# A change to a kernel

A Trainium2 kernel in raw Bass. Each change is traced through the code before it is run; then its result is given, and at the end why.

## The inputs

From the reference program:

~~~python
kernel_name = 'mk_flamingo_gated_d2_seqx_r4_5016f5'
~~~

The reference program's inputs, by name, type and shape:

~~~text
x: float32 [8, 256, 512]
ctx_2048: float32 [8, 256, 512]
g_xattn: float32 [2]
g_ffn: float32 [2]
L0_xattn_Wh: float32 [4, 128, 128]
L0_xattn_wg_w: float32 [512, 512]
L0_xattn_wo_w: float32 [512, 512]
L0_xattn_gn_gamma: float32 [512]
L0_xattn_gn_beta: float32 [512]
L0_ffn_W_up: float32 [512, 512]
L0_ffn_W_down: float32 [512, 512]
L0_ffn_W_gate: float32 [8, 512]
L0_ffn_W_expert: float32 [512, 512]
L1_ffn_w_gate: float32 [512, 64]
L1_ffn_w_shared_up: float32 [512, 256]
L1_ffn_w_shared_down: float32 [128, 512]
L1_ffn_w_up: float32 [64, 512, 128]
L1_ffn_w_down: float32 [64, 64, 512]
~~~

## The kernel

This version passes the check below. Parts that the changes do not touch are left out, as marked.

~~~python
from contextlib import ExitStack
import numpy as np
import concourse.bass as bass
from concourse import mybir
F32 = mybir.dt.float32
BF16 = mybir.dt.bfloat16
U32 = mybir.dt.uint32
ALU = mybir.AluOpType
ACT = mybir.ActivationFunctionType
AX = mybir.AxisListType
P = 128
NB, S, D = 8, 256, 512
T = S // P
NT = NB * T
KC = D // P
# ... lines 16 to 18 left out
G = 4
NG = HS // G
E0 = 8
E1, HE, TOPK, CAP = 64, 64, 6, 256
HT = CAP // P
HC = 2 * HT
# ... lines 25 to 42 left out
def build(nc, io, out):
# ... lines 44 to 50 left out
    with ExitStack() as outer:
        def sem(name):
            return outer.enter_context(nc.semaphore(name))
        def sb(name, shape, dt=F32, ctx=outer):
            return ctx.enter_context(nc.sbuf_tensor(name, shape, dt))
# ... lines 56 to 66 left out
        with ExitStack() as mid:
# ... lines 68 to 89 left out
            banks = mid.enter_context(nc.psum_tensor("banks", [P, 2 * KC, D], F32))
# ... lines 91 to 131 left out
def setup_and_scores(nc, io, outer, mid, v):
# ... lines 133 to 136 left out
    sb = lambda n, s, d=F32: mid.enter_context(nc.sbuf_tensor(n, s, d))
    put, banks = v["put"], v["banks"]
    mask = put("mask", [P, T, H0, S], 0)
    cT = [put(f"a_cT{u}", [P, KC, S], 8 + 4 * u) for u in range(2)]
# ... lines 141 to 149 left out
    gates = sb("gates", [P, 4])
# ... lines 151 to 169 left out
    def sync(sp):
# ... lines 171 to 205 left out
        last = NB // 2 - 1
# ... lines 207 to 230 left out
    def scalar(act):
# ... lines 232 to 234 left out
        A = nc.scalar.activation
# ... lines 236 to 260 left out
    def vector(dve):
# ... lines 262 to 268 left out
        with dve.Fori(0, NB // 2) as i:
            for u in range(2):
# ... lines 271 to 273 left out
                for t in range(T):
                    last = nc.vector.bn_stats(st[:, t, :], xin[u][:, t, :])
                link(last, chain, base)
                for t in range(T):
                    last = nc.vector.bn_aggr(mv[:, t, :], st[:, t, :])
# ... lines 279 to 282 left out
                for t in range(T):
                    last = nc.vector.tensor_scalar(xn[u][:, t, :], xin[u][:, t, :], mv[:, t, 0:1], rstd[:, t:t + 1], ALU.subtract, ALU.mult)
# ... lines 285 to 304 left out
    def tensor(pe):
        mm = nc.tensor.matmul
# ... lines 307 to 309 left out
        for h in range(H0):
            last = mm(pX[:, h * P:(h + 1) * P], whT[:, h, :], whT[:, h, :], start=True, stop=True)
        last.then_inc(gram_mm, 1)
# ... lines 313 to 317 left out
        def turn(i, u, c):
            pe.wait_ge(xn_ok, at(i, c))
            for t in range(T):
                for k in range(KC):
                    last = nc.tensor.transpose(pX[:, k * S + t * P:k * S + (t + 1) * P], xn[u][:, t, k * P:(k + 1) * P], ident[:, :])
            last.then_inc(xT_mm, 1)
        def values(i, u):
# ... lines 325 to 328 left out
            for t in range(T):
                for h in range(H0):
                    last = mm(pY[:, t * D + h * P:t * D + (h + 1) * P], cT[u][:, h, t * P:(t + 1) * P], wh[:, h, :], start=True, stop=True)
            last.then_inc(v_mm, 1)
        def queries(i, u):
            pe.wait_ge(xT_ok, at(i, u))
            for h in range(H0):
                last = mm(pX[:, h * S:(h + 1) * S], gram[:, h, :], xnT[u][:, h, :], start=True, stop=True)
            last.then_inc(q_mm, 1)
        def scores(i, u):
            for h in range(H0):
                mm(pS[h // 2][:, (h % 2) * S:(h % 2 + 1) * S], cT[u][:, h, 0:P], qT[:, h, :], start=False, stop=False, skip_group_check=True)
                last = mm(pS[2][:, h * P:(h + 1) * P], cT[u][:, h, P:S], qT[:, h, P:S], start=False, stop=False, skip_group_check=True)
            last.then_inc(cT_free, 1)
# ... lines 343 to 360 left out
        for k in range(3):
            last = mm(pS[k][:, :], zeros[:, 0:P], zeros[:, :], start=False, stop=True, skip_group_check=True)
        last.then_inc(s_mm, 1)
# ... lines 364 to 366 left out
R.x0+3 T.S2+1 T.V7+2 T.Z1+2 T.A1+2 R.acc+2 T.add1+2 T.cT+1 F.next+0 F.gateB+0 T.S3+1 T.P0+1 R.stats+2 F.x1a+0 R.keep+2 T.S4+1 T.M0+1 F.x1b+0 T.Q0+1
R.turnA+2 R.norm+2 F.stats2+0 R.turnB+2 F.norm2+0 T.Q1+1 T.V0+1 F.turn2A+0 F.turn2B+0 R.gates+2 T.S5+1 R.top+2 F.best+0 F.mix+0 R.x1+3 T.S6+1 F.upA+0
T.S7+1 F.upB+0 T.Q2+1 F.weight+0 T.P1+1 F.expert0+0 F.expert1+0 R.slots+2 T.sum0a+1 R.x2+3 T.M1+1 R.weigh+2 T.Q3+1 F.down0+0 F.keys+0 R.pos+2 R.x3+3
T.Q4+1 F.down1+0 T.Q5+1 T.sum0b+1 T.sum0c+1 T.V1+1 T.V2+1 F.stats3+0 T.Z0+1 T.V3+1 F.norm3+0 T.A0+1 T.Q6+1
""".split()]
STEPS = 7
ENDING = [(u.split("/")[0], int(u.split("/")[1])) for u in """
F.out0/7 R.x0/4 T.S0/6 F.out1/7 T.sum1a/5 F.stats/7 T.add0/5 T.S1/6 F.norm/7 F.gateA/7 T.Q7/5 T.cT/6 T.sum1b/5 F.turnA/7 T.V4/5 T.sum1c/5 T.V5/5
# ... lines 375 to 386 stand in the diff
LB = NB - 1
LATE = (3, 4, 5, 6)
UPS = tuple(c for c in range(NB) if c not in LATE)
RELEASES = {
    "F.out0": ("n_ok", 2, 1), "F.out1": ("n_ok", 2, 2), "F.turnA": ("yT_ok", 2, 1), "F.turnB": ("yT_ok", 2, 2),
    "F.gateA": ("zT_ok", 2, 1), "F.gateB": ("zT_ok", 2, 2), "F.x1a": ("x1_ok", 2, 1), "F.x1b": ("x1_ok", 2, 2),
    "F.turn2A": ("x2T_ok", 2, 1), "F.turn2B": ("x2T_ok", 2, 2), "F.mix": ("mix_ok", 2, 2),
    "F.upA": ("uT_ok", 2, 1), "F.upB": ("uT_ok", 2, 2), "F.expert0": ("e_ok", 2, 1), "F.expert1": ("e_ok", 2, 2),
# ... lines 395 to 403 stand in the diff
    units = [(name, s - lag) for s in range(STEPS) for name, lag in ORDER if 0 <= s - lag < NB]
    units[units.index(("F.gateA", 0))] = ("G.gateA", 0)
    units[units.index(("F.gateB", 0))] = ("G.gateB", 0)
    units.insert(units.index(("F.out1", 0)) + 1, ("G.second", 0))
    early = {("F.x1b", 0): (("G.out0", 1), ("G.out1", 1)), ("F.weight", 0): (("F.stats", 1), ("F.norm", 1)),
             ("F.norm3", 0): (("F.turnA", 1), ("F.turnB", 1), ("F.gateA", 1))}
    moved = [(f"F.{n}", 1) for n in ("out0", "out1", "stats", "norm", "turnA", "turnB", "gateA")]
    units = [u for unit in units if unit not in moved for u in (unit, *early.get(unit, ()))]
# ... lines 412 to 425 stand in the diff
def quad_holders():
# ... lines 427 to 435 stand in the diff
def nth_norm(b, k):
    return {(0, 3): 4, (1, 1): 3}.get((b, k), 3 * b + k)
def steps(stages):
    assert set(stages) <= {name for name, _ in SCHEDULE}
# ... lines 440 to 442 left out
def main_loop(nc, io, outer, mid, v):
    sem = lambda n: outer.enter_context(nc.semaphore(n))
    sb = lambda n, s, d=F32: mid.enter_context(nc.sbuf_tensor(n, s, d))
# ... lines 446 to 451 left out
    put, banks, at_done, stored, consts_ok = (v[n] for n in "put banks a_done a_stored a_consts".split())
    probs = [put(f"t_probs{k}", [P, G, D], 8 * k) for k in range(NP)]
    key = [put(f"b_key{u}", [P, T, D], 32 + 4 * u) for u in range(2)]
    qry = [put(f"b_qry{u}", [P, T, D], 40 + 4 * u) for u in range(2)]
    xs = [put(f"f_xs{u}", [P, T, D], 48 + 4 * u) for u in range(2)]
    psum0 = put("t_psum", [P, G, D], 56)
    acc = [put(f"r_acc{u}", [P, T, D], 64 + 4 * u) for u in range(2)]
# ... lines 459 to 462 left out
    norm = put("f_norm", [P, T, D], 93)
# ... lines 464 to 466 left out
    cT = put("b_cT", [P, KC, S], 109)
# ... lines 468 to 480 left out
    att = sb("t_att", [P, D])
    nmx = two("t_nmx", [P, KC, G])
    nmr = sb("t_nmr", [P, 2, KC, G])
    nmp = sb("t_nmp", [P, KC, G, HD], BF16)
    mrow = two("t_mrow", [P, D], BF16)
# ... lines 486 to 488 left out
    top = sb("r_top", [P, T, 8])
# ... lines 490 to 495 left out
    slot = sb("r_slot", [P, T, E1])
    etop = sb("r_etop", [P, T, 8])
    sig = sb("r_sig", [P, T, 8])
# ... lines 499 to 508 stand in the diff
    W = {}
    for name in (
            "o_mm", "nT_mm", "gate_mm", "x1_mm", "x2T_mm", "lg_mm", "up_mm", "ex_mm", "dn_mm",
            "s_mm", "mT_mm", "st_mm", "pv_mm", "z_mm",
# ... lines 513 to 515 left out
            "mx_ok", "nmp_ok", "sum_ok", "sums_ok", "att_ok", "x3_ok",
# ... lines 517 to 520 left out
        W[name] = sem("b_" + name)
    last = lambda b, t: b + 1 + t
# ... lines 523 to 536 left out
    def sync(sp):
        def f_keys(b):
            since(sp, W["st_mm"], 8 * (b - 1))
            sp.dma_start(key[b % 2][:, :, :], io["ctx"][b, :, :].rearrange("(t p) d -> p t d", p=P)).then_inc(W[f"key_in{b % 2}"], 16)
        def t_values(b):
            since(sp, W["pv_mm"], 8 * b)
            sp.dma_start(cT[:, :, :], io["ctxT"][b, :, :].rearrange("p (k s) -> p k s", k=KC)).then_inc(W["cT_in"], 16)
# ... lines 544 to 552 left out
        def r_acc(b):
            if b == NB - 2:
                first_pairs()
            sp.wait_ge(W["x3_ok"], 2 * b + 2)
            sp.dma_start(acc_d[b * T:(b + 1) * T, :, :].rearrange("t p d -> p t d"), acc[b % 2][:, :, :]).then_inc(W[f"accst{b % 2}"], 16)
# ... lines 558 to 567 left out
    def gpsimd(pool):
# ... lines 569 to 578 left out
            def stage(b):
                pool.wait_ge(W["f_var"], nth_norm(b, k))
                g_.tensor_tensor(rstdF[:, :], vepsF[:, :], mhalf[:, :], ALU.pow).then_inc(W["f_rstd_ok"], 1)
# ... lines 582 to 585 left out
        def last_rsqrt(t):
            def stage(b):
                pool.wait_ge(W["r_var"], last(b, t))
                g_.tensor_tensor(rstdR[:, t:t + 1], vepsR[:, t:t + 1], mhalf[:, t:t + 1], ALU.pow).then_inc(W["r_rstd_ok"], 1)
            return stage
        def sum_up(g, n):
            s = KC * g + n
            def stage(b):
# ... lines 594 to 597 left out
                if n == 1:
                    since(pool, W["z_mm"], 2 * b + g)
                    first = probs[(s - 1) % NP]
                    if g == 1 and b < LB:
                        pool.wait_ge(W["q_ok"], 2 * b + 4)
                else:
                    pool.wait_ge(W["sum_ok"], 3 * (2 * b + g) + n - 1)
                    first = psum0
                for q in range(G):
                    ins = g_.tensor_tensor(psum0[:, q, :], first[:, q, :], probs[s % NP][:, q, :], ALU.add)
                ins.then_inc(W["sum_ok"], 1)
            return stage
        def add(g):
            def stage(b):
                pool.wait_ge(W["att_ok"], 2 * b + g + 1)
                since(pool, W[f"accst{b % 2}"], 16 * (b // 2))
                g_.tensor_tensor(acc[b % 2][:, g, :], xs[b % 2][:, g, :], att[:, :], ALU.add).then_inc(W["x3_ok"], 1)
            return stage
# ... lines 616 to 619 left out
        def send_rows(n):
            def stage(b):
                if n == 0:
                    pool.wait_ge(W["route_ok"], b + 1)
                    if b == 0:
                        pool.wait_ge(W["xs_zero"], 16 * PAIRS)
                per = T * TOPK // 4
# ... lines 627 to 644 stand in the diff
        def f_affine(half):
            def stage(b):
                if b == 0:
                    act.wait_ge(v["gate_in"], 16 * 3)
                act.wait_ge(W["nT_mm"], 2 * b + half + 1)
                p = halves(bank(f"F.turn{'AB'[half]}", b))
                for j in range(2):
                    k = 2 * half + j
                    done = A(hT[:, k, :], p[:, j, :], ACT.Identity, bias=beta[:, k:k + 1], scale=gamma[:, k:k + 1])
                done.then_inc(W["yT_ok"], 1)
            return stage
        def f_turn2(half):
            def stage(b):
                act.wait_ge(W["x2T_mm"], 2 * b + half + 1)
                A(normT[:, 2 * half:2 * half + 2, :], halves(bank(f"F.turn2{'AB'[half]}", b)), ACT.Copy).then_inc(W["x2T_ok"], 1)
            return stage
        def f_best(b):
            act.wait_ge(W["gap_ok"], b + 1)
            p = halves(bank("F.mix", b))
            for t in range(T):
                done = A(p[:, t, 0:1], m8[:, t, 0:1], ACT.Exp, bias=m8[:, t, 1:2], scale=-1.0)
            done.then_inc(W["egap_ok"], 1)
        def f_up(half):
            def stage(b):
                act.wait_ge(W["up_mm"], 2 * b + half + 1)
                A(hT[:, 2 * half:2 * half + 2, :], halves(bank(f"F.up{'AB'[half]}", b)), ACT.Relu).then_inc(W["uT_ok"], 1)
            return stage
# ... lines 672 to 678 stand in the diff
            def stage(b):
                e = 8 * b + s
                since(act, W["pv_mm"], e - NP + 1)
                before = 2 * b + g - 1
                since(act, W["sum_ok"], 3 * before + (1, 1, 2, 3)[n])
                act.wait_ge(W["st_mm"], e + 1)
                A(probs[s % NP][:, :, :], quad[:, :, :], ACT.Exp, scale=SCALE1).then_inc(W["exp_ok"], 1)
# ... lines 686 to 696 stand in the diff
        def keep(g):
            def stage(b):
                act.wait_ge(W["pv_mm"], 8 * b + 4 * g + 4)
                since(act, W["x3_ok"], 2 * b + g)
                A(att[:, :], pV[:, :], ACT.Copy).then_inc(W["kept_ok"], 1)
            return stage
        def r_turn(half):
            def stage(b):
                act.wait_ge(W["x4T_mm"], 2 * b + half + 1)
                since(act, W["nr_kept"], 16 * b)
                A(normRT[:, 2 * half:2 * half + 2, :], halves(bank(f"R.turn{'AB'[half]}", b)), ACT.Copy).then_inc(W["x4T_ok"], 1)
            return stage
        def r_exps(part):
            def stage(b):
                each, ts, n = tiles(b, part)
                act.wait_ge(W["top_ok"], n)
                A(etop[:, ts, :], top[:, ts, :], ACT.Exp, scale=-1.0).then_inc(W["etop_ok"], 1)
                act.wait_ge(W["etop_ok"], 2 * n - 1)
                A(etop[:, ts, :], etop[:, ts, :], ACT.Identity, bias=ones32[:, 0:1]).then_inc(W["etop_ok"], 1)
            return stage
        def last_turn(t):
            def stage(b):
                act.wait_ge(W["x4T_mm"], 2 * b + t + 1)
                act.wait_ge(W["nr_kept"], 16 * b)
                A(normRT[:, :, t * P:(t + 1) * P], bank(f"L.turn{t}", b)[:, :].rearrange("p (k s) -> p k s", k=KC), ACT.Copy).then_inc(W["x4T_ok"], 1)
# ... lines 722 to 733 left out
        stages = {"F.turnA": f_affine(0), "F.turnB": f_affine(1), "F.turn2A": f_turn2(0), "F.turn2B": f_turn2(1), "F.best": f_best,
                  "F.upA": f_up(0), "F.upB": f_up(1), "T.M0": rows_of(0), "T.M1": rows_of(1), "T.V3": keep(0), "T.V7": keep(1),
                  "R.turnA": r_turn(0), "R.turnB": r_turn(1), "R.pos": r_exps(None),
                  "L.M0": rows_of(0), "L.M1": rows_of(1), "L.V3": keep(0), "L.V7": keep(1)}
# ... lines 738 to 747 left out
        def shared_raw(c):
            def stage(b):
                act.wait_ge(W["su_mm"], c + 1)
                A(raw[c], bank(f"L.up{c}", b)[:, :], ACT.Copy).then_inc(W["raw_ok"], 1)
# ... lines 752 to 756 left out
    def vector(dve):
        V = nc.vector
# ... lines 759 to 766 left out
        def moments(stream, st, mv, veps, ok):
# ... lines 768 to 770 left out
            V.tensor_scalar(veps[:, :], mv[:, :, 1], (GN_EPS if ok == "f_var1" else LN_EPS), None, ALU.add).then_inc(W[ok[:5]], 1)
# ... lines 772 to 785 left out
            def stage(b):
                dve.wait_ge(W["yT_ok"], 2 * b + half + 1)
                dve.wait_ge(W["gate_mm"], 2 * b + half + 1)
                V.scalar_tensor_tensor(out=zT[:, 2 * half:2 * half + 2, :], in0=halves(quad[:, G - 1 - half, :] if b == 0 else bank(f"F.gate{'AB'[half]}", b)), scalar=0.0,
                                       in1=hT[:, 2 * half:2 * half + 2, :], op0=ALU.max, op1=ALU.mult).then_inc(W["zT_ok"], 1)
            return stage
        def f_res1(t):
            def stage(b):
                dve.wait_ge(W["x1_mm"], 2 * b + t + 1)
                if t == 0:
                    dve.wait_ge(W["x_in"], 16 * (b + 1))
                V.scalar_tensor_tensor(out=xs[b % 2][:, t, :], in0=bank(f"F.x1{'ab'[t]}", b)[:, :], scalar=tg_x[:, 0:1],
                                       in1=xin[:, t, :], op0=ALU.mult, op1=ALU.add).then_inc(W["x1_ok"], 1)
# ... lines 799 to 816 left out
        def f_weight(b):
# ... lines 818 to 822 left out
            for t in range(T):
                V.scalar_tensor_tensor(out=x[:, t, 0:MIX], in0=p[:, t, E0:D // 2], scalar=rw[:, t:t + 1],
                                       in1=x[:, t, 0:MIX], op0=ALU.mult, op1=ALU.add).then_inc(W["mix_ok"], 1)
        def f_expert(t):
            def stage(b):
                x = xs[b % 2]
                dve.wait_ge(W["ex_mm"], 2 * b + t + 1)
                V.scalar_tensor_tensor(out=x[:, t, MIX:D], in0=bank(f"F.expert{t}", b)[:, 0:D - MIX], scalar=rw[:, t:t + 1],
                                       in1=x[:, t, MIX:D], op0=ALU.mult, op1=ALU.add).then_inc(W["e_ok"], 1)
            return stage
        def f_down(t):
            def stage(b):
                x = xs[b % 2]
                dve.wait_ge(W["dn_mm"], 2 * b + t + 1)
                dve.wait_ge(W["mix_ok"], 2 * b + t + 1)
                dve.wait_ge(W["e_ok"], 2 * b + t + 1)
                V.scalar_tensor_tensor(out=x[:, t, :], in0=bank(f"F.down{t}", b)[:, :], scalar=tg_f[:, 0:1], in1=x[:, t, :],
                                       op0=ALU.mult, op1=ALU.add).then_inc(W["x2_ok"], 1)
# ... lines 841 to 847 left out
        def f_norm3(b):
            dve.wait_ge(W["f_rstd_ok"], nth_norm(b, 3))
            for t in range(T):
                V.tensor_scalar(qry[b % 2][:, t, :], xs[b % 2][:, t, :], mvF[:, t, 0:1], rstdF[:, t:t + 1],
                                ALU.subtract, ALU.mult).then_inc(W["q_ok"], 1)
        def maxima(n):
            g, m = n // KC, n % KC
            def stage(b):
# ... lines 856 to 862 stand in the diff
                dve.wait_ge(W["mx_ok"], 8 * b + KC * (g + 1))
                dve.wait_ge(W["zero_ok"], 1)
                since(dve, W["mT_mm"], 2 * b + g)
                link("t", V.tensor_copy(nmp[:, :, :, 0], nmx[g][:, :, :]))
                link("t", V.tensor_tensor(nmr[:, 0, :, :], nmx[g][:, :, :], nmp[:, :, :, 0], ALU.subtract))
                link("t", V.tensor_copy(nmp[:, :, :, 1], nmr[:, 0, :, :]))
                link("t", V.tensor_tensor(nmr[:, 1, :, :], nmr[:, 0, :, :], nmp[:, :, :, 1], ALU.subtract))
                V.tensor_copy(nmp[:, :, :, 2], nmr[:, 1, :, :]).then_inc(W["nmp_ok"], 1)
# ... lines 871 to 881 stand in the diff
                dve.wait_ge(W["sums_ok"], 2 * b + g + 1)
                link("t", V.reciprocal(rcol[:, :], blocks[:, :, 0]))
                link("t", V.transpose(rsum, rcol[:, :].unsqueeze(2).broadcast_to([P, D // HD, HD])))
# ... lines 885 to 890 stand in the diff
            for t in range(T):
                ins = V.bn_stats(stR[:, t, :], acc[b % 2][:, t, :])
            link("r", ins)
            moments("r", stR, mvR, vepsR, "r_var")
        def last_stats(t):
            def stage(b):
                dve.wait_ge(W["x3_ok"], 2 * b + t + 1)
                link("r", V.bn_stats(stR[:, t, :], acc[b % 2][:, t, :]))
                link("r", V.bn_aggr(mvR[:, t, :], stR[:, t, :]))
                V.tensor_scalar(vepsR[:, t:t + 1], mvR[:, t, 1:2], LN_EPS, None, ALU.add).then_inc(W["r_var"], 1)
# ... lines 901 to 903 left out
        def last_norm(t):
            def stage(b):
                dve.wait_ge(W["r_rstd_ok"], last(b, t))
                if t == 0:
                    dve.wait_ge(W[f"xscat{b % 2}"], 16 * T * TOPK * (b // 2))
                    dve.wait_ge(W["x4T_mm"], 2 * b)
                V.tensor_scalar(normR[b % 2][:, t, 0:D], acc[b % 2][:, t, :], mvR[:, t, 0:1], rstdR[:, t:t + 1],
                                ALU.subtract, ALU.mult).then_inc(W["x4n_ok"], 1)
                if t == 0:
                    next_tokens(b)
# ... lines 914 to 923 left out
        def r_top(part):
            def stage(b):
# ... lines 926 to 929 left out
                gates = lambda t: bank("R.gates", b) if part is None else bank(f"L.gates{t}", b)
# ... lines 931 to 960 left out
        def r_slots(part):
            def stage(b):
# ... lines 963 to 966 left out
                held = bank("R.pos" if part is None else f"L.pos{part}", b)
# ... lines 968 to 976 left out
                V.tensor_scalar(xaddr[u][:, ts, :], slot8[:, :, 0:TOPK], -1.0, float(ROWS_END), ALU.mult, ALU.add).then_inc(W["route_ok"], 1)
            return stage
        def r_weigh(part):
            def stage(b):
                each, ts, n = tiles(b, part)
                dve.wait_ge(W["etop_ok"], 2 * n)
                link("r", V.reciprocal(sig[:, ts, :], etop[:, ts, :]))
                link("r", V.tensor_reduce(wsum[:, 0, ts], sig[:, ts, 0:TOPK], axis=AX.X, op=ALU.add))
                link("r", V.reciprocal(wsum[:, 1, ts], wsum[:, 0, ts]))
                for t in each:
                    V.tensor_scalar(comb_all[:, b * T + t, :], sig[:, t, 0:TOPK], wsum[:, 1, t:t + 1], tg_f[:, 1:2], ALU.mult, ALU.mult)
            return stage
        stages = {"G.gateA": f_gate(0), "G.gateB": f_gate(1), "F.stats": f_stats, "F.norm": f_norm, "F.stats2": f_stats2, "F.norm2": f_norm2, "F.best": f_best, "F.weight": f_weight,
                  "F.stats3": f_stats3, "F.norm3": f_norm3, "T.P0": parts(0), "T.P1": parts(1), "T.A0": attended(0), "T.A1": attended(1),
                  "R.stats": r_stats, "R.norm": r_norm, "R.top": r_top(None), "R.slots": r_slots(None), "R.weigh": r_weigh(None),
                  "L.P0": parts(0), "L.P1": parts(1), "L.A0": attended(0), "L.A1": attended(1)}
        for t in range(T):
            stages[f"F.gate{'AB'[t]}"] = f_gate(t)
# ... lines 995 to 1000 stand in the diff
            stages[f"L.slots{t}"] = r_slots(t)
            stages[f"L.weigh{t}"] = r_weigh(t)
        for n in range(KC * NG):
            stages[f"T.S{n}"] = stages[f"L.S{n}"] = maxima(n)
        steps(stages)
    def tensor(pe):
        mm, tr = nc.tensor.matmul, nc.tensor.transpose
        def open_bank(name, b):
            k, before = WORK[name, b]
            if before:
                pe.wait_ge(W[before[0]], before[1])
            return work[k]
# ... lines 1013 to 1016 left out
        def transposes(dst, src, half, ready, first):
            for t in range(T):
                pe.wait_ge(ready, first + t)
# ... lines 1020 to 1023 left out
        def by_rows(dst, lhs, w, t, ready=None, first=0):
            for k in range(KC):
                if ready and k % 2 == 0:
                    pe.wait_ge(ready, first + k // 2)
                ins = mm(dst, lhs[:, k, t * P:(t + 1) * P], w[:, k, :], start=(k == 0), stop=(k == KC - 1))
            return ins
        def by_features(dst, w, rhs, half, ready=None, first=0):
            for j in range(2):
                o = 2 * half + j
                for k in range(KC):
                    if ready and j == 0 and k % 2 == 0:
                        pe.wait_ge(ready, first + k // 2)
                    ins = mm(dst[:, j * S:(j + 1) * S], w[:, k, o * P:(o + 1) * P], rhs[:, k, :], start=(k == 0), stop=(k == KC - 1))
            return ins
        def f_out(s):
            def stage(b):
# ... lines 1040 to 1045 left out
                dst = quad[:, s, :] if b == 1 else open_bank(f"F.out{s}", b)
# ... lines 1047 to 1052 left out
        def f_turn(half):
            def stage(b):
                transposes(open_bank(f"F.turn{'AB'[half]}", b), norm, half, W["n_ok"], 2 * b + 1).then_inc(W["nT_mm"], 1)
            return stage
        def f_gate(half):
            def stage(b):
                if half == 0:
                    pe.wait_ge(W["xnT_in"], 16 * (b + 1))
                by_features(open_bank(f"F.gate{'AB'[half]}", b), wg, xnT, half).then_inc(W["gate_mm"], 1)
            return stage
        def first_gate(b):
            pe.wait_ge(W["xnT_in"], 16)
            pe.wait_ge(v["gate_in"], 16 * 3)
            by_features(quad[:, G - 1, :], wg, xnT, 0).then_inc(W["gate_mm"], 1)
        def second_gate(b):
            by_features(quad[:, G - 2, :], wg, xnT, 1).then_inc(W["gate_mm"], 1)
        def f_x1(t):
            def stage(b):
                if b == 0:
                    pe.wait_ge(v["wo_in"], 16)
                by_rows(open_bank(f"F.x1{'ab'[t]}", b)[:, :], zT, wo, t, W["zT_ok"], 2 * b + 1).then_inc(W["x1_mm"], 1)
            return stage
        def f_turn2(half):
            def stage(b):
                transposes(open_bank(f"F.turn2{'AB'[half]}", b), norm, half, W["x2n_ok"], 2 * b + 1).then_inc(W["x2T_mm"], 1)
            return stage
        def f_mix(b):
            if b == 0:
                pe.wait_ge(v["ffn_in"], 16 * 3)
            dst = halves(open_bank("F.mix", b))
# ... lines 1083 to 1085 left out
        def f_up(half):
            def stage(b):
                if b == 0:
                    pe.wait_ge(v["ffn_in"], 16 * 3)
                by_features(open_bank(f"F.up{'AB'[half]}", b), wupT, normT, half, W["x2T_ok"], 2 * b + 1).then_inc(W["up_mm"], 1)
            return stage
        def f_expert(t):
            def stage(b):
                pe.wait_ge(W["x2T_ok"], 2 * b + 2)
                by_rows(open_bank(f"F.expert{t}", b)[:, 0:D - MIX], normT, wmix[:, :, D // 2:EX], t).then_inc(W["ex_mm"], 1)
            return stage
        def f_down(t):
            def stage(b):
                by_rows(open_bank(f"F.down{t}", b)[:, :], hT, wdnT, t, W["uT_ok"], 2 * b + 1).then_inc(W["dn_mm"], 1)
            return stage
        def scores(n):
            g, m = n // KC, n % KC
            def stage(b):
                if m == 0:
                    pe.wait_ge(W["q_ok"], 2 * b + g + 1)
# ... lines 1106 to 1114 stand in the diff
            g, n = s // KC, s % KC
            def stage(b):
                pe.wait_ge(W["exp_ok"], 8 * b + s + 1)
                if s == 0:
# ... lines 1119 to 1124 stand in the diff
                    mm(pV[q * HD:(q + 1) * HD, :], cT[:, n, r:r + HD], probs[s % NP][:, q, :], start=(n == 0), stop=(n == KC - 1))
                for q in range(G):
                    ins = mm(z[q * HD:(q + 1) * HD, :], ones32[:, :], probs[s % NP][:, q, :], start=(n == 0), stop=(n == KC - 1))
                ins.then_inc(W["pv_mm"], 1)
            return stage
# ... lines 1130 to 1136 stand in the diff
            return stage
        def shifted(s):
            g, n = s // KC, s % KC
            def stage(b):
                if n == 0:
                    pe.wait_ge(W["mrow_ok"], 2 * b + g + 1)
                open_quad(f"{'TL'[b == LB]}.Q{s}", b)
                for q in range(G):
                    r = slice(q * HD, (q + 1) * HD)
                    mm(quad[:, q, :], key[b % 2][r, g, n * P:(n + 1) * P], qry[b % 2][r, g, :], start=True, stop=False)
                for q in range(G):
                    r = slice(q * HD, q * HD + 3)
                    ins = mm(quad[:, q, :], ones16[r, :], mrow[g][r, :], start=False, stop=True)
                ins.then_inc(W["st_mm"], 1)
            return stage
        def weighted(s):
            g, n = s // KC, s % KC
            def stage(b):
                pe.wait_ge(W["exp_ok"], 8 * b + s + 1)
                if s == 0:
                    pe.wait_ge(W["cT_in"], 16 * (b + 1))
                if n == 0:
                    since(pe, W["kept_ok"], 2 * b + g)
                for q in range(G):
                    r = (g * G + q) * HD
                    ins = mm(pV[q * HD:(q + 1) * HD, :], cT[:, n, r:r + HD], probs[s % NP][:, q, :], start=(n == 0), stop=(n == KC - 1))
                ins.then_inc(W["pv_mm"], 1)
            return stage
        def sums(g):
            def stage(b):
                dst = open_bank(f"T.Z{g}", b)
                pe.wait_ge(W["sum_ok"], 3 * (2 * b + g) + 3)
                for q in range(G):
                    ins = mm(dst[q * HD:(q + 1) * HD, :], ones32[:, :], psum0[:, q, :], start=True, stop=True)
                ins.then_inc(W["z_mm"], 1)
            return stage
        def r_turn(half):
            def stage(b):
                if b == 0:
                    pe.wait_ge(v["route_in"], 16 * 3)
                transposes(open_bank(f"R.turn{'AB'[half]}", b), normR[b % 2], half, W["x4n_ok"], 2 * b + 1).then_inc(W["x4T_mm"], 1)
            return stage
        def r_gates(b):
            pe.wait_ge(W["x4T_ok"], 2 * b + 2)
            dst = open_bank("R.gates", b)
# ... lines 1182 to 1184 left out
        def last_turn(t):
            def stage(b):
                pe.wait_ge(W["x4n_ok"], 2 * b + t + 1)
                dst = open_bank(f"L.turn{t}", b)
                for k in range(KC):
                    ins = tr(dst[:, k * P:(k + 1) * P], normR[b % 2][:, t, k * P:(k + 1) * P], ident[:, :])
                ins.then_inc(W["x4T_mm"], 1)
            return stage
        def last_gates(t):
            def stage(b):
                pe.wait_ge(W["x4T_ok"], 2 * b + t + 1)
                by_rows(open_bank(f"L.gates{t}", b)[:, 0:E1], normRT, wg1, t).then_inc(W["gt_mm"], 1)
            return stage
        def last_pos(t):
            def stage(b):
                pe.wait_ge(W["m_ok"], last(b, t))
                dst = open_bank(f"L.pos{t}", b)
                mm(dst[:, 0:E1], before16[:, :], chosen16[:, t, :], start=True, stop=False)
                if t == 1:
                    mm(dst[:, 0:E1], ones16[:, :], chosen16[:, 0, :], start=False, stop=False)
                mm(dst[:, 0:E1], ones16[:, :], cum16[b % 2][:, :], start=False, stop=True).then_inc(W["pos_mm"], 1)
            return stage
        def shared_up(c):
            def stage(b):
                if c == 0:
                    pe.wait_ge(W["nr_in"], 16 * (len(UPS) - 1))
                if UPS[c] == LB:
                    pe.wait_ge(W["x4T_ok"], 2 * b + 2)
                by_features(open_bank(f"L.up{c}", b), wsu, normRT if UPS[c] == LB else nrT[c], 0).then_inc(W["su_mm"], 1)
            return stage
        def r_pos(b):
            pe.wait_ge(W["m_ok"], b + 1)
            dst = open_bank("R.pos", b)
# ... lines 1218 to 1223 left out
        stages = {"G.first": first_gate, "G.second": second_gate, "F.mix": f_mix, "T.M0": rows_of(0), "T.M1": rows_of(1), "T.Z0": sums(0), "T.Z1": sums(1),
                  "R.gates": r_gates, "R.pos": r_pos, "L.M0": rows_of(0), "L.M1": rows_of(1)}
# ... lines 1226 to 1247 left out
    v.update(W=W, quad=quad, work=work, pV=pV, xg=xg, eo=eo, xT=xT, e_acc=e_acc, diag=diag, shT=shT, raw=raw)
    return dict(sync=sync, gpsimd=gpsimd, scalar=scalar, vector=vector, tensor=tensor)
def ring_turns(banks, tiles, halves):
# ... lines 1251 to 1260 left out
    before = {f: (copied(*fills[i - banks]), halves * fills[i - banks][1] + fills[i - banks][2] + 1)
# ... lines 1262 to 1267 left out
def experts(nc, io, out, outer, mid, v):
    XB, OB = 4, 4
    HC = HT * 2
    HALF = TOPK // 2
    sem = lambda n: outer.enter_context(nc.semaphore(n))
    sb = lambda n, s, d=F32: mid.enter_context(nc.sbuf_tensor(n, s, d))
# ... lines 1274 to 1281 left out
    W, xg, eo, xT, acc, diag, shT, wsd, raw, tg_f = (v[n] for n in "W xg eo xT e_acc diag shT wsd raw tg_f".split())
# ... lines 1283 to 1289 left out
    slot_of, before = ring_turns(len(ring), HC, HT)
# ... lines 1291 to 1301 left out
    def sync(sp):
# ... lines 1303 to 1312 left out
        def load_acc(n):
            per = NT // 4
# ... lines 1315 to 1359 left out
    def scalar(act):
        A = nc.scalar.activation
# ... lines 1362 to 1413 left out
        V = nc.vector
# ... lines 1415 to 1485 left out
    def tensor(pe):
        mm, tr = nc.tensor.matmul, nc.tensor.transpose
# ... lines 1488 to 1493 left out
        def transpose(p, e):
# ... lines 1495 to 1497 left out
            for t in range(HT):
                dst = open_ring("turn", p, e, t)
                for k in range(KC):
                    last = tr(dst[:, k * P:(k + 1) * P], xg[u][:, HT * e + t, k * P:(k + 1) * P], ident[:, :])
                last.then_inc(T_mm, 1)
        def up(p, j):
# ... lines 1504 to 1511 left out
            for k in range(KC):
                for e in range(2):
                    last = mm(pU[j][HE * e:HE * (e + 1), 0:CAP], wu[u][:, e, k, j * HE:(j + 1) * HE],
                              xT[p % 3][:, e, k, :], start=(k == 0), stop=(k == KC - 1))
            last.then_inc((gate_mm, up_mm)[j], 1)
        def down(p, t):
# ... lines 1518 to 1520 left out
            dst = [open_ring("down", p, t, e) for e in range(2)]
            for e in range(2):
                last = mm(dst[e][:, :], hT[p % 2][HE * e:HE * (e + 1), t * P:(t + 1) * P], wd[u][HE * e:HE * (e + 1), :],
# ... lines 1524 to 1545 left out
        def halves(i):
# ... lines 1547 to 1559 left out
            for k in range(HALF):
                last = mm(pD[i % HC][:, :], diag[i % 2][:, k, :], parts[u][:, k, :], start=False, stop=(k == HALF - 1))
            last.then_inc(half_mm, 1)
        def late_up(n):
# ... lines 1564 to 1568 left out
            for j in range(2):
                for k in range(KC):
                    last = mm(pU[n % 2][:, j * S:(j + 1) * S], wsu[:, k, j * P:(j + 1) * P], lateT[n][:, k, :],
# ... lines 1572 to 1582 left out
def kernel(x, ctx_2048, g_xattn, g_ffn, L0_xattn_Wh, L0_xattn_wg_w, L0_xattn_wo_w, L0_xattn_gn_gamma,
# ... lines 1584 to 1590 left out
    arrays = {
# ... lines 1592 to 1594 left out
        "gates": c(np.concatenate([np.tile(a(g_xattn)[None, :], (P, 1)), np.tile(a(g_ffn)[None, :], (P, 1))], axis=1)),
# ... lines 1596 to 1617 left out
~~~

## The check

Each version is built for the chip and then run in the instruction-level simulator with its race detector on. The run must end, and the outputs must be finite and agree with the reference within bounds. A version can fail by a data race, a semaphore race, a deadlock, NaN or inf, wrong values, a read of memory that it has not written, or a refusal by the build. The simulator fills memory that was never written with NaN and refuses most reads of bytes that still belong to an earlier tile.

## Change 1, to the kernel above

~~~diff
--- before.py
+++ after.py
@@ -375,12 +375,12 @@
 T.S2/6 F.turnB/7 F.gateB/7 T.S3/6 T.P0/6 T.Z1/5 T.V6/5 R.x1/4 T.V7/5 T.S4/6 T.add1/5 T.A1/5 T.M0/6 R.stats/5 F.x1a/7 T.Q0/6 F.x1b/7 T.Q1/6 R.norm/5
 F.stats2/7 T.V0/6 R.turnA/5 R.turnB/5 T.V1/6 F.norm2/7 T.S5/6 F.turn2A/7 F.turn2B/7 R.gates/5 T.S6/6 F.keys/7 F.mix/7 R.top/5 F.best/7 T.S7/6 T.P1/6
 F.upA/7 T.Q2/6 F.weight/7 F.upB/7 F.expert0/7 T.Q3/6 T.M1/6 R.x2/4 R.weigh/5 F.expert1/7 T.sum0a/6 R.pos/5 T.V2/6 T.sum0b/6 T.Q4/6 R.keep/5 R.slots/5
-F.down0/7 T.sum0c/6 T.Q5/6 F.down1/7 T.Q6/6 T.V3/6 T.Z0/6 T.Q7/6 R.x0/5 F.stats3/7 L.load/7 F.norm3/7 T.A0/6 R.x1/5 T.V4/6 T.V5/6 L.S0/7 T.add0/6
-L.S1/7 L.S2/7 L.S3/7 R.acc/6 L.S4/7 L.P0/7 T.sum1a/6 L.S5/7 T.V6/6 L.M0/7 T.sum1b/6 T.sum1c/6 R.x3/4 T.A1/6 T.add1/6 T.Z1/6 T.V7/6 L.S6/7 L.up0/7
-L.Q0/7 R.stats/6 T.cT/7 R.turnA/6 R.turnB/6 R.norm/6 L.S7/7 R.gates/6 L.Q1/7 L.V0/7 R.x2/5 R.pos/6 L.Q2/7 L.M1/7 R.x3/5 R.x0/6 L.V1/7 L.Q3/7 R.keep/6
-L.P1/7 L.V2/7 L.Q4/7 L.V3/7 R.top/6 L.Q5/7 L.V4/7 R.weigh/6 L.Q6/7 L.V5/7 L.Q7/7 L.turn0/7 R.x1/6 L.V6/7 R.slots/6 L.V7/7 L.A0/7 L.add0/7 L.gates0/7
-L.up1/7 L.stats0/7 R.x2/6 R.x3/6 L.add1/7 L.pos0/7 L.norm0/7 L.A1/7 L.top0/7 L.up2/7 L.stats1/7 F.next/7 L.slots0/7 L.rows0/7 L.turn1/7 R.acc/5
-L.norm1/7 L.top1/7 L.gates1/7 L.pos1/7 L.up3/7 L.slots1/7 L.weigh1/7 L.rows1/7 L.weigh0/7
+F.down0/7 T.sum0c/6 T.Q5/6 F.down1/7 T.Q6/6 T.V3/6 T.Z0/6 T.Q7/6 F.stats3/7 L.load/7 R.x3/4 F.norm3/7 T.A0/6 L.V4/6 L.V5/6 T.add0/6 R.x0/5 L.S0/7
+L.V6/6 L.V7/6 T.cT/7 T.A1/6 L.S1/7 L.S2/7 T.add1/6 R.x1/5 L.S3/7 L.P0/7 R.x2/5 L.S4/7 L.S5/7 L.S6/7 L.S7/7 L.M0/7 R.x3/5 R.acc/5 R.acc/6 L.Q0/7
+R.stats/6 L.P1/7 R.norm/6 L.M1/7 L.Q1/7 L.V0/7 R.turnA/6 R.turnB/6 L.Q2/7 L.V1/7 R.gates/6 R.keep/6 L.Q3/7 L.V2/7 R.top/6 L.Q4/7 L.V3/7 R.pos/6
+L.A0/7 L.add0/7 L.stats0/7 R.slots/6 R.x0/6 L.Q5/7 L.V4/7 L.norm0/7 R.x1/6 R.weigh/6 L.Q6/7 L.turn0/7 L.V5/7 R.x2/6 L.Q7/7 L.gates0/7 L.top0/7 R.x3/6
+L.V6/7 L.pos0/7 L.slots0/7 L.rows0a/7 L.V7/7 L.A1/7 L.add1/7 L.stats1/7 L.rows0b/7 L.norm1/7 L.turn1/7 L.gates1/7 L.top1/7 L.pos1/7 L.slots1/7 L.rows1/7
+L.weigh0/7 L.weigh1/7 L.up0/7 L.up1/7 L.up2/7 L.up3/7 F.next/7
 """.split()]
 NW = 3
 NP = 4
@@ -395,9 +395,9 @@
     "F.down0": ("x2_ok", 2, 1), "F.down1": ("x2_ok", 2, 2),
     "T.M0": ("mrow_ok", 2, 1), "T.M1": ("mrow_ok", 2, 2), "T.Z0": ("sums_ok", 2, 1), "T.Z1": ("sums_ok", 2, 2),
     "R.turnA": ("x4T_ok", 2, 1), "R.turnB": ("x4T_ok", 2, 2), "R.gates": ("mark_ok", 1, 1), "R.pos": ("route_ok", 1, 1),
-    "L.M0": ("mrow_ok", 2, 1), "L.M1": ("mrow_ok", 2, 2), "L.V0": ("sums_ok", 2, 1), "L.V4": ("sums_ok", 2, 2),
+    "L.M1": ("mrow_ok", 2, 2), "L.V0": ("sums_ok", 2, 1), "L.V4": ("sums_ok", 2, 2),
     "L.turn0": ("x4T_ok", 2, 1), "L.turn1": ("x4T_ok", 2, 2), "L.gates0": ("mark_ok", 1, 1), "L.gates1": ("mark_ok", 1, 2),
-    "L.pos0": ("route_ok", 1, 1), "L.pos1": ("route_ok", 1, 2),
+    "L.pos0": ("route_ok", 1, 1), "L.pos1": ("route_ok", 1, 2), "L.S7": ("mx_ok", 8, 8),
 } | {f"L.up{c}": ("raw_ok", 0, c + 1) for c in range(len(UPS))}
 QUADS = {f"{p}.{u}{n}": (s, n + 1) for u, s in (("S", "mx_ok"), ("Q", "exp_ok")) for n in range(8) for p in "TL"}
 def schedule():
@@ -412,14 +412,20 @@
     return [("G.first", 0)] + units + ENDING
 SCHEDULE = schedule()
 def occupants():
-    placed, order = {}, []
+    placed, order, lent = {}, [], False
+    free = lambda old, c: (RELEASES[old][0], RELEASES[old][1] * c + RELEASES[old][2])
     for name, b in SCHEDULE:
-        if name in RELEASES:
+        if name == "L.S1":
+            placed[name, b] = [free(*holder) for holder in order[-NW:]]
+            lent = True
+        elif name == "L.S7":
+            order += [(name, b)] * NW
+            lent = False
+        elif name in RELEASES:
+            assert not lent
             before = None
             if len(order) >= NW:
-                old, c = order[-NW]
-                s, per, k = RELEASES[old]
-                before = (s, per * c + k)
+                before = free(*order[-NW])
             placed[name, b] = (len(order) % NW, before)
             order.append((name, b))
     return placed
@@ -427,9 +433,13 @@
     held, waits = ("n_ok", 4), {}
     for name, b in SCHEDULE:
         if name in QUADS:
-            waits[name, b] = held
             s, k = QUADS[name]
-            held = (s, 8 * b + k)
+            if name.startswith("L.S") and k > 1:
+                waits[name, b] = (s, 8 * b + k - 2) if k > 2 else None
+            else:
+                waits[name, b] = held
+            if not name.startswith("L.S") or k % 2:
+                held = (s, 8 * b + k)
     return waits
 WORK = occupants()
 QUAD = quad_holders()
@@ -499,10 +509,15 @@
     wsum = sb("r_wsum", [P, 2, T])
     xaddr = two("r_xaddr", [P, T, TOPK], U32)
     quad = banks[:, 0:G, :]
+    quad_b = banks[:, G:2 * G, :]
     work = [banks[:, G + k, :] for k in range(NW)]
     pV = banks[:, G + NW, :]
     def bank(name, b):
         return work[WORK[name, b][0]]
+    def scores_at(n, b):
+        return quad_b if b == LB and n % 2 else quad
+    def maxima_rows(g, b):
+        return quad[:, 0, :] if (g, b) == (0, LB) else bank(f"{'TL'[b == LB]}.M{g}", b)
     def out_bank(t, b):
         return quad[:, t, :] if b == 1 else bank(f"F.out{t}", b)
     halves = lambda t: t[:, :].rearrange("p (k s) -> p k s", k=2)
@@ -627,18 +642,18 @@
                 for j in range(n * per, (n + 1) * per):
                     send_row(b, j // TOPK, j % TOPK)
             return stage
-        def last_rows(t):
+        def last_rows(t, first, end):
             def stage(b):
                 pool.wait_ge(W["route_ok"], last(b, t))
-                for k in range(TOPK):
+                for k in range(first, end):
                     send_row(b, t, k)
             return stage
         steps({"R.stats": r_rsqrt, "F.stats": f_rsqrt(1), "F.stats2": f_rsqrt(2), "F.stats3": f_rsqrt(3),
                "T.add0": add(0), "T.add1": add(1), "T.sum0a": sum_up(0, 1), "T.sum0b": sum_up(0, 2), "T.sum0c": sum_up(0, 3),
                "T.sum1a": sum_up(1, 1), "T.sum1b": sum_up(1, 2), "T.sum1c": sum_up(1, 3),
                "R.x0": send_rows(0), "R.x1": send_rows(1), "R.x2": send_rows(2), "R.x3": send_rows(3),
-               "L.add0": add(0), "L.add1": add(1), "L.stats0": last_rsqrt(0), "L.stats1": last_rsqrt(1),
-               "L.rows0": last_rows(0), "L.rows1": last_rows(1)})
+               "L.stats0": last_rsqrt(0), "L.stats1": last_rsqrt(1),
+               "L.rows0a": last_rows(0, 0, 4), "L.rows0b": last_rows(0, 4, TOPK), "L.rows1": last_rows(1, 0, TOPK)})
     def scalar(act):
         A = nc.scalar.activation
         act.wait_ge(consts_ok, 5)
@@ -672,7 +687,7 @@
         def rows_of(g):
             def stage(b):
                 act.wait_ge(W["mT_mm"], 2 * b + g + 1)
-                A(mrow[g][:, :], bank(f"{'TL'[b == LB]}.M{g}", b)[:, :].bitcast(BF16)[:, 0:D], ACT.Copy).then_inc(W["mrow_ok"], 1)
+                A(mrow[g][:, :], maxima_rows(g, b)[:, :].bitcast(BF16)[:, 0:D], ACT.Copy).then_inc(W["mrow_ok"], 1)
             return stage
         def exps(s):
             g, n = s // KC, s % KC
@@ -686,11 +701,7 @@
             return stage
         def last_exps(n):
             def stage(b):
-                if n < NP:
-                    act.wait_ge(W["pv_mm"], 8 * b - NP + n + 1)
-                    act.wait_ge(W["sum_ok"], 3 * (2 * b - 1) + (1, 1, 2, 3)[n])
-                else:
-                    act.wait_ge(W["pv_mm"], 8 * b - NP + n + 1)
+                act.wait_ge(W["pv_mm"], 8 * b - NP + n + 1)
                 act.wait_ge(W["st_mm"], 8 * b + n + 1)
                 A(probs[n % NP][:, :, :], quad[:, :, :], ACT.Exp, scale=SCALE1).then_inc(W["exp_ok"], 1)
             return stage
@@ -856,7 +867,7 @@
                 dve.wait_ge(W["s_mm"], 8 * b + n + 1)
                 if m == 0:
                     since(dve, W["nmp_ok"], 2 * b + g - 1)
-                V.tensor_reduce(nmx[g][:, m, :], quad[:, :, :], axis=AX.X, op=ALU.max, negate=True).then_inc(W["mx_ok"], 1)
+                V.tensor_reduce(nmx[g][:, m, :], scores_at(n, b)[:, :, :], axis=AX.X, op=ALU.max, negate=True).then_inc(W["mx_ok"], 1)
             return stage
         def parts(g):
             def stage(b):
@@ -871,11 +882,12 @@
             return stage
         def attended(g):
             def stage(b):
-                if b < LB:
+                by_pool = 2 * b + g < 2 * LB - 1
+                if by_pool:
                     dve.wait_ge(W["z_mm"], 2 * b + g + 1)
                 else:
                     dve.wait_ge(W["pv_mm"], 8 * b + KC * (g + 1))
-                z = bank(f"T.Z{g}" if b < LB else f"L.V{KC * g}", b)
+                z = bank(f"T.Z{g}" if by_pool else f"L.V{KC * g}", b)
                 blocks = rsum.rearrange("p (b r) -> p b r", r=HD)
                 since(dve, W["att_ok"], 2 * b + g)
                 V.transpose(rsum, z[:, :]).then_inc(W["sums_ok"], 1)
@@ -885,6 +897,12 @@
                 dve.wait_ge(W["kept_ok"], 2 * b + g + 1)
                 V.scalar_tensor_tensor(out=att[:, :], in0=att[:, :], scalar=tg_x[:, 1:2], in1=rsum,
                                        op0=ALU.mult, op1=ALU.mult).then_inc(W["att_ok"], 1)
+            return stage
+        def last_add(g):
+            def stage(b):
+                dve.wait_ge(W["att_ok"], 2 * b + g + 1)
+                dve.wait_ge(W[f"accst{b % 2}"], 16 * (b // 2))
+                V.tensor_tensor(acc[b % 2][:, g, :], xs[b % 2][:, g, :], att[:, :], ALU.add).then_inc(W["x3_ok"], 1)
             return stage
         def r_stats(b):
             dve.wait_ge(W["x3_ok"], 2 * b + 2)
@@ -995,6 +1013,7 @@
             stages[f"F.x1{'ab'[t]}"] = f_res1(t)
             stages[f"F.expert{t}"] = f_expert(t)
             stages[f"F.down{t}"] = f_down(t)
+            stages[f"L.add{t}"] = last_add(t)
             stages[f"L.stats{t}"] = last_stats(t)
             stages[f"L.norm{t}"] = last_norm(t)
             stages[f"L.top{t}"] = r_top(t)
@@ -1106,9 +1125,14 @@
                 if n == 0:
                     pe.wait_ge(W[f"key_in{b % 2}"], 16 * (b // 2 + 1))
                 open_quad(f"{'TL'[b == LB]}.S{n}", b)
+                if (n, b) == (1, LB):
+                    for s, count in WORK["L.S1", b]:
+                        pe.wait_ge(W[s], count)
+                    pe.wait_ge(W["kept_ok"], 2 * b)
+                dst = scores_at(n, b)
                 for q in range(G):
                     r = slice(q * HD, (q + 1) * HD)
-                    ins = mm(quad[:, q, :], qry[b % 2][r, g, m * P:(m + 1) * P], key[b % 2][r, g, :], start=True, stop=True)
+                    ins = mm(dst[:, q, :], qry[b % 2][r, g, m * P:(m + 1) * P], key[b % 2][r, g, :], start=True, stop=True)
                 ins.then_inc(W["s_mm"], 1)
             return stage
         def last_weighted(s):
@@ -1119,6 +1143,8 @@
                     pe.wait_ge(W["cT_in"], 16 * (b + 1))
                 if n == 0:
                     pe.wait_ge(W["kept_ok"], 2 * b + g)
+                if (s, b) == (0, LB):
+                    pe.wait_ge(W["mx_ok"], 8 * b + 8)
                 z = open_bank(f"L.V{s}", b) if n == 0 else bank(f"L.V{KC * g}", b)
                 for q in range(G):
                     r = (g * G + q) * HD
@@ -1130,7 +1156,11 @@
         def rows_of(g):
             def stage(b):
                 pe.wait_ge(W["nmp_ok"], 2 * b + g + 1)
-                dst = open_bank(f"{'TL'[b == LB]}.M{g}", b)[:, :].bitcast(BF16)
+                if (g, b) == (0, LB):
+                    pe.wait_ge(W["mx_ok"], 8 * b + 7)
+                    dst = maxima_rows(g, b)[:, :].bitcast(BF16)
+                else:
+                    dst = open_bank(f"{'TL'[b == LB]}.M{g}", b)[:, :].bitcast(BF16)
                 for m in range(KC):
                     ins = tr(dst[:, m * P:(m + 1) * P], nmp[:, m, :, :].rearrange("p h k -> p (h k)"), ident16[:, :])
                 ins.then_inc(W["mT_mm"], 1)
~~~

### Trace

1. The diff, in order:
- ENDING: T.Z1/6, T.sum1a..c/6 and T.V4..V7/6 leave; L.V4..L.V7/6 come in; L.S1..S7 run back to back; rows0 splits in two; R.acc/5 goes before R.acc/6.
- RELEASES: L.M0 leaves; L.S7 joins as `("mx_ok", 8, 8)`.
- `occupants`: L.S1 borrows all three work banks, L.S7 hands them back.
- `quad_holders`: L.S alternates between two quads.
- `quad_b` is banks 4..7 (three work banks and pV); `scores_at` and `maxima_rows` are added.
- gpsimd: `last_rows(t, first, end)`; L.add moves to vector as `last_add`.
- `last_exps` loses its sum_ok wait.
- `maxima`, `attended`, `scores`, `last_weighted` and `rows_of` follow the new buffers.

2. Batch 6, group 1 without Pool sums. `by_pool = 2 * b + g < 2 * LB - 1` gives 13 < 13 for (6,1), which is false. T.A1/6 therefore waits pv_mm 56 and reads `bank("L.V4", 6)`, opened by L.V4/6. Its release is sums_ok 2*6+2 = 14, and T.A1/6 is the fourteenth increment. L.V4/6 waits kept_ok 13, given by T.V3/6. The keep for L.V7/6 waits x3_ok 13, given by T.add0/6. These close.

3. Does `last_exps` still protect probs? For n=0 it waits pv_mm 53, which is L.V4/6, the last reader of slot 0, whose increment follows the z matmuls. No Pool sum reads slots filled by group (6,1). Group (6,0) sums were already waited for by the T.Q4..Q7/6 exps (`3 * before + (1, 1, 2, 3)[n]`, before = 12). Closed.

4. Borrowed banks at L.S1/7. The last openers before it are F.down1/7, T.Z0/6, L.V4/6, so PE waits x2_ok 16, sums_ok 13, sums_ok 14. pV is covered by `pe.wait_ge(W["kept_ok"], 2 * b)` = 14, which is L.V7/6's keep. T.A1/6 stands before L.S1 on vector, so 14 is reachable. No released name stands between L.S1 and L.S7, so the `assert not lent` holds.

5. Quad alternation. L.S2 waits mx_ok 57 (L.S0 reduced), L.S3 waits 58, L.S7 waits 62. L.S1 gets `None`; the body of `open_quad` is left out, so its treatment of None is not settled here. L.M0 waits mx_ok 63, so L.S6's quad has been read, then writes quad bank 0. L.Q0 waits mrow_ok 15 before `open_quad`, so the ACT read of that bank is over. Closed apart from the left-out body.

6. `last_add` on vector. L.add0/7 waits att_ok 15 and accst1 48 (R.acc/1, 3, 5). x3_ok now has increments from two engines: could 15 come before Pool's 14? att_ok 15 needs kept_ok 15, whose keep does `since(act, W["x3_ok"], 2 * b + g)` = 14. The order is fixed. Both inputs and the output are SBUF, legal for VectorE. Closed.

7. Work ring after L.S7. `order += [(name, b)] * NW` leaves the tail S7, S7, S7. Walking ENDING for names in RELEASES:
- L.M1/7: `order[-3]` = L.S7, waits mx_ok 64.
- L.V0/7: `order[-3]` = L.S7, same wait.
- R.turnA/6: `order[-3]` = L.S7, same wait.
- R.turnB/6: tail M1, V0, turnA; waits L.M1's mrow_ok 16.
- R.gates/6: tail V0, turnA, turnB; `order[-3]` = L.V0.

L.V0's release is `("sums_ok", 2, 1)`, so `free` gives sums_ok 2*7+1 = 15. The slot agrees: with L.V0 in slot k, R.gates is three fills later and lands in k again.

8. Who brings sums_ok to 15, and can it happen in time? Every `attended` adds one: batches 0..6 give 14, so the fifteenth is L.A0/7. With b = 7, g = 0, `by_pool` is 14 < 13, false, so vector does `dve.wait_ge(W["pv_mm"], 8 * b + KC * (g + 1))`, that is pv_mm 60, before `V.transpose(rsum, z[:, :]).then_inc(W["sums_ok"], 1)`.

pv_mm is 56 after batch 6; L.V0, V1, V2, V3 of batch 7 bring 57, 58, 59, 60. The PE units in ENDING read `L.Q1/7 L.V0/7 R.turnA/6 R.turnB/6 L.Q2/7 L.V1/7 R.gates/6 ... L.Q3/7 L.V2/7 ... L.Q4/7 L.V3/7`. `r_gates` runs on tensor and calls `open_bank("R.gates", b)`, which does `pe.wait_ge(W[before[0]], before[1])` with sums_ok 15. At that point pv_mm can be at most 58.

L.V2 and L.V3 stand behind this wait in the same tensor stream. The Trainium skill's page on the architecture gives each engine its own instruction stream with semaphores between them, and the tensor page's reordering only pulls weight loads forward while MATMULs stay in program order. L.V3 therefore cannot pass R.gates.

9. Could the old order have had the same shape? There R.turnA, R.turnB and R.gates stood before L.V0/7, and after L.V0 came R.pos/6, L.M1 and then L.V4, which needed sums_ok 15 only after L.V3 had been issued. So the constant is sound for the old order; the new order puts three further openings (R.turnA, R.turnB, R.gates) between L.V0 and L.V3 in a ring of three banks.

10. Remaining places. L.P1 waits mT_mm 15 from L.M0, issued earlier on PE. L.A1 reads `bank("L.V4", 7)`. `last_rows(0, 0, 4)` and `(0, 4, TOPK)` cover rows 0..5 once. None shows a further fault in the printed lines.

11. Weighing. The cycle is PE at R.gates/6 waiting for sums_ok 15, vector at L.A0/7 waiting for pv_mm 60, and pv_mm 60 coming from L.V3/7 behind R.gates/6 on PE. Every link is in printed lines and no timing avoids it. The unseen `open_quad` with None is only a possibility. The forecast is that the kernel stops there.

Verdict before the run: it deadlocks (chance of passing: 4 in 100).

### Result

The version deadlocked.

~~~text
DeadlockException: Deadlock detected!
simulate(): machine quiescent with 54 timeline(s) still parked — deadlock:
  core 0 I-1169: parked on SemWait { wait: SyncWait { sync_type: semaphore, id: 178, ant_name: Some("b_r_var"), wait_mode: sem_ge_imm, wait_value: Some(8), wait_reg: None }, receive_overhead_ns: 35 }
  core 0 I-2409: parked on SemWait { wait: SyncWait { sync_type: semaphore, id: 151, ant_name: Some("b_st_mm"), wait_mode: sem_ge_imm, wait_value: Some(60), wait_reg: None }, receive_overhead_ns: 8 }
  core 0 I-308: parked on SemWait { wait: SyncWait { sync_type: semaphore, id: 177, ant_name: Some("b_x3_ok"), wait_mode: sem_ge_imm, wait_value: Some(16), wait_reg: None }, receive_overhead_ns: 0 }
  core 0 I-4451: parked on SemWait { wait: SyncWait { sync_type: semaphore, id: 155, ant_name: Some("b_gt_mm"), wait_mode: sem_ge_imm, wait_value: Some(7), wait_reg: None }, receive_overhead_ns: 7 }
[cut]
~~~

## Trying a fix

Step 8 found it: b_gt_mm 7 is R.top/6, b_st_mm 60 L.Q3's exp, both behind R.gates/6. The cut message omits sums_ok. The same slip hides later: L.pos0/7 reuses L.V4's bank, awaiting sums_ok 16 before L.V7. Opening L.V0 and L.V4 later cures both.

~~~diff
--- before.py
+++ after.py
@@ -378,6 +378,6 @@
 F.down0/7 T.sum0c/6 T.Q5/6 F.down1/7 T.Q6/6 T.V3/6 T.Z0/6 T.Q7/6 F.stats3/7 L.load/7 R.x3/4 F.norm3/7 T.A0/6 L.V4/6 L.V5/6 T.add0/6 R.x0/5 L.S0/7
 L.V6/6 L.V7/6 T.cT/7 T.A1/6 L.S1/7 L.S2/7 T.add1/6 R.x1/5 L.S3/7 L.P0/7 R.x2/5 L.S4/7 L.S5/7 L.S6/7 L.S7/7 L.M0/7 R.x3/5 R.acc/5 R.acc/6 L.Q0/7
-R.stats/6 L.P1/7 R.norm/6 L.M1/7 L.Q1/7 L.V0/7 R.turnA/6 R.turnB/6 L.Q2/7 L.V1/7 R.gates/6 R.keep/6 L.Q3/7 L.V2/7 R.top/6 L.Q4/7 L.V3/7 R.pos/6
-L.A0/7 L.add0/7 L.stats0/7 R.slots/6 R.x0/6 L.Q5/7 L.V4/7 L.norm0/7 R.x1/6 R.weigh/6 L.Q6/7 L.turn0/7 L.V5/7 R.x2/6 L.Q7/7 L.gates0/7 L.top0/7 R.x3/6
+R.stats/6 L.P1/7 R.norm/6 L.M1/7 L.Q1/7 R.turnA/6 R.turnB/6 L.V0/7 L.Q2/7 L.V1/7 R.gates/6 R.keep/6 L.Q3/7 L.V2/7 R.top/6 L.Q4/7 L.V3/7 R.pos/6
+L.A0/7 L.add0/7 L.stats0/7 R.slots/6 R.x0/6 L.Q5/7 L.norm0/7 R.x1/6 R.weigh/6 L.Q6/7 L.turn0/7 L.V4/7 L.V5/7 R.x2/6 L.Q7/7 L.gates0/7 L.top0/7 R.x3/6
 L.V6/7 L.pos0/7 L.slots0/7 L.rows0a/7 L.V7/7 L.A1/7 L.add1/7 L.stats1/7 L.rows0b/7 L.norm1/7 L.turn1/7 L.gates1/7 L.top1/7 L.pos1/7 L.slots1/7 L.rows1/7
 L.weigh0/7 L.weigh1/7 L.up0/7 L.up1/7 L.up2/7 L.up3/7 F.next/7
~~~

R.gates/6 now waits x4T_ok 13 and R.pos/6 waits 14. L.turn0 waits sums_ok 15 behind L.V3, L.V4 waits mark_ok 7, and L.pos0 waits x4T_ok 15. L.turn1 waits sums_ok 16, behind L.V7. The exps of L.Q5 and L.Q6 need only pv_mm 58 and 59, so the later L.V4 starves neither. The remaining risk is a race or a count in left-out lines that the first stop hid. Chance of passing: 82 in 100.

The patched version passed the check.

The pass confirms that the two moves let the simulated kernel end with right values; it was not run on a chip. They cure the fault, but no run tested the `L.V4` move alone. `L.V0` no longer precedes the `R.turn` pair, and `L.V4` gives up its place ahead of `L.norm0` and `L.turn0`. By the printed ring, moving `L.V7` and `L.A1` before `L.pos0` and `L.slots0` would clear the second cycle too; that was not run. Reading `b_gt_mm` 7 as `R.top/6` rests on left-out lines.

## Why change 1 failed

`occupants()` hands out the work banks strictly in turn, so between an accumulator's first matmul and its last at most two other openings may stand on PE; a third takes its bank and waits for a release behind itself.

The order before the change kept this. `R.turnA`, `R.turnB` and `R.gates` stood before `L.V0`, with only `R.pos` and `L.M1` before `L.V3`. After `L.V4` only `L.turn0` was opened before `L.V7`.

The new ENDING broke it twice. After `L.V0` it opens `R.turnA`, `R.turnB` and `R.gates` before `L.V3`, which is the cycle of step 8. After `L.V4` it opens `L.turn0`, `L.gates0` and `L.pos0` before `L.V7`. The release of `L.V4` comes from `L.A1`, which waits `pv_mm` 8*7+8 = 64, while PE at `L.pos0` can have given at most 63. Vector also has `L.slots0` before `L.A1`. The first stop hid this second cycle.

A chip would hang too (not run): the Trainium skill's TensorE page keeps matmuls in program order, and its hang page names unsatisfiable waits as a cause.

The trace in hindsight. Step 8 decided it, with step 7's bank walk. The counts of steps 3 to 6 agree on a recount.

One detail of step 11 is false: vector is not yet at `L.A0/7`, because `R.top/6` stands before it in ENDING and reads the gates, so vector is most likely parked there (the wait lines of `r_top` are left out). `L.A0/7` is thus blocked by `R.gates/6` in two ways, and the cycle stands.

Step 5 left `None` for `L.S1` open because the body of `open_quad` is left out; the patched version keeps that entry and passes, so in the simulator it is harmless. Step 9 rightly finds the old order free of the cycle.

Step 7 stopped its walk at `R.gates/6`, and step 10 found no further fault. Five openings later `L.pos0/7` meets the bank of `L.V4/7` in the same way.

To carry over. When a reordering moves bank openings between the first matmul of an accumulation and its last, recount the ring to its end, not only to the first fault: an opening that takes the accumulator's bank waits for a release that needs matmuls queued behind it on the same engine.
